# A change to a kernel

A Trainium2 kernel in raw Bass. Each change is traced through the code before it is run; then its result is given, and at the end why.

## The inputs

From the reference program:

~~~python
kernel_name = 'mk_seq_preln_d1_jaxref_r8_fae5c9'
_drawn_inputs = setup_inputs
def setup_inputs(seed: int=0):
    np.random.seed(seed)
    _w = jnp.asarray
    def _L0_attn_setup():
        import math
        import jax, jax.numpy as jnp
        import numpy as np
        B, T, D = (2, 256, 256)
        H = 16
        HD = D // H
        key = jax.random.key(seed)
        k1, k2, k3 = jax.random.split(key, 3)
        x = jax.random.normal(k1, (B, T, D), dtype=jnp.float32)
        w_attn = jax.random.normal(k2, (D, 3 * D), dtype=jnp.float32) * (1.0 / math.sqrt(D))
        w_proj = jax.random.normal(k3, (D, D), dtype=jnp.float32) * (1.0 / math.sqrt(D))
        return {'x': x, 'w_attn': w_attn, 'w_proj': w_proj}
    _L0_attn_in = _L0_attn_setup()
    def _L0_ffn_setup():
        import jax, jax.numpy as jnp
        import numpy as np
        from jax import lax
        H = 256
        I = 128
        E = 32
        K = 4
        SH_I = 256
        EPS = 1e-06
        def _rmsnorm(x, w, eps=EPS):
            var = jnp.mean(jnp.square(x.astype(jnp.float32)), axis=-1, keepdims=True)
            return (x * lax.rsqrt(var + eps)).astype(x.dtype) * w
        key = jax.random.key(seed)
        ks = jax.random.split(key, 8)
        s = lambda d: 1.0 / np.sqrt(d)
        return {'x': jax.random.normal(ks[0], (2, 256, H), jnp.float32), 'norm_w': jnp.ones((H,), jnp.float32), 'router_w': jax.random.normal(ks[1], (E, H), jnp.float32) * s(H), 'w1': jax.random.normal(ks[2], (E, H, 2 * I), jnp.float32) * s(H), 'w2': jax.random.normal(ks[3], (E, I, H), jnp.float32) * s(I), 'sg': jax.random.normal(ks[4], (H, SH_I), jnp.float32) * s(H), 'su': jax.random.normal(ks[5], (H, SH_I), jnp.float32) * s(H), 'sd': jax.random.normal(ks[6], (SH_I, H), jnp.float32) * s(SH_I)}
    _L0_ffn_in = _L0_ffn_setup()
    _d = {'L0_attn_x': _L0_attn_in['x'], 'L0_attn_w_attn': _L0_attn_in['w_attn'], 'L0_attn_w_proj': _L0_attn_in['w_proj'], 'L0_ffn_norm_w': _L0_ffn_in['norm_w'], 'L0_ffn_router_w': _L0_ffn_in['router_w'], 'L0_ffn_w1': _L0_ffn_in['w1'], 'L0_ffn_w2': _L0_ffn_in['w2'], 'L0_ffn_sg': _L0_ffn_in['sg'], 'L0_ffn_su': _L0_ffn_in['su'], 'L0_ffn_sd': _L0_ffn_in['sd']}
    _x0 = _d['L0_attn_x']
    _d['L0_attn_x'] = jax.random.normal(jax.random.fold_in(jax.random.key(seed), 1), (1, 1024, 256), dtype=_x0.dtype)
    del _x0
    return _d
def setup_inputs(seed=0):
    import zlib
    import numpy as np
    out = dict(_drawn_inputs(seed))
    spreads = {'L0_ffn_norm_w': (1.0, 0.2)}
    factors = {}
    for name, (base, spread) in spreads.items():
        noise = np.random.default_rng([zlib.crc32(name.encode()), seed]).standard_normal(out[name].shape)
        drawn = base * np.exp(spread * noise) if base else spread * noise
        out[name] = jnp.asarray(drawn.astype(out[name].dtype))
    for name, factor in factors.items():
        out[name] = (out[name] * factor).astype(out[name].dtype)
    return out
~~~

## The kernel

This version passes the check below. Parts that the changes do not touch are left out, as marked.

~~~python
from contextlib import ExitStack
import concourse.bass as bass
from concourse import mybir
F32 = mybir.dt.float32
F32R = mybir.dt.float32r
BF16 = mybir.dt.bfloat16
I32 = mybir.dt.int32
U32 = mybir.dt.uint32
ALU = mybir.AluOpType
ACT = mybir.ActivationFunctionType
X = mybir.AxisListType.X
P = 128
T, D = 1024, 256
TILES = T // P
DC = D // P
HEADS, HD = 16, 16
QK_SCALE = HD ** -0.5
PARTS = 6
ROWS = 2 + PARTS * HD
VW = HD + 1
EXPERTS, TOPK, INNER = 32, 4, 128
MAX_BLOCKS = (T * TOPK + EXPERTS * (P - 1)) // P
SLOTS = MAX_BLOCKS * P
RING = 4
P_RING = 4
EPS_LN, EPS_RMS = 1e-5, 1e-6
NEG = -1e30
def max_units():
    units, first, last = [], [], []
    for i in range(TILES):
        first.append(len(units))
        width = (i + 1) * P
        w0 = min(width, 512)
        per = 512 // w0
# ... lines 35 to 43 left out
def prob_units():
    units, first = [], []
    for i in range(TILES):
        first.append(len(units))
        per = 2 if i < 4 else 1
        for h in range(0, HEADS, per):
            units.append((i, list(range(h, h + per))))
    return units, first
def layer(nc, x, w_attn, w_proj, norm_w, router_w, w1, w2, sg, su, sd, out):
    A_UNITS, A_FIRST, A_LAST = max_units()
    B_UNITS, B_FIRST = prob_units()
    NB = len(B_UNITS)
    STEPS = NB + 8
# ... lines 57 to 88 left out
    order = [("max_turn", 0)] + [job for jobs in pe_at for job in jobs]
    turn = {job: n for n, job in enumerate(order)}
    ctx = ExitStack()
    with ctx:
        start = nc.sbuf_base + (-nc.sbuf_base) % 64
        end = nc.sbuf_usable_end
        cursor = [start]
        def sb(name, shape, dt, at=None):
            size = int(mybir.dt.size(dt))
            for n in shape[1:]:
                size *= n
            if at is None:
                at = cursor[0]
                cursor[0] += size + (-size) % 64
                assert cursor[0] <= end, (name, cursor[0], end)
            return nc.alloc_sbuf_tensor_at(name, shape, dt, offset=at)
        KB = 1024
        w1_at = cursor[0]
        w1_sb = sb("w1_sb", [P, EXPERTS * DC * D], F32)
        gathered = sb("gathered", [P, TILES * TOPK, D], F32, w1_at)
# ... lines 109 to 115 left out
        ys_sb = sb("ys_sb", [P, RING, D], F32, k_at)
        silu_sb = sb("silu_sb", [P, RING, P], F32, k_at + 4 * KB)
        xs_tok = sb("xs_tok", [P, RING, D], F32, k_at + 16 * KB)
        xs_feat = sb("xs_feat", [P, RING, DC, P], F32, k_at + 20 * KB)
# ... lines 120 to 126 left out
        base = x_sb
        feat_at = cursor[0]
        xn_feat = sb("xn_feat", [P, DC, T], F32)
        h_feat = sb("h_feat", [P, DC, T], F32, feat_at)
        st_at = cursor[0]
        qk_tok = sb("qk_tok", [P, 2, 2 * HEADS, ROWS], BF16)
        rest = sb("rest", [P, 2, 2 * HEADS, HD], F32)
        probs = sb("probs", [P, P_RING, T], F32, st_at)
        onehot = sb("onehot", [P, TILES, TOPK, EXPERTS], F32, st_at)
        slot_of = sb("slot_of", [P, TILES, TOPK, EXPERTS], F32, st_at + 4 * KB)
        below = sb("below", [1, MAX_BLOCKS, EXPERTS], F32, st_at + 8 * KB)
        wa_at = cursor[0]
        wa_sb = sb("wa_sb", [P, DC, 3 * D], F32)
        wp_sb = sb("wp_sb", [P, DC, D], F32)
        sg_sb = sb("sg_sb", [P, DC, D], F32)
        su_sb = sb("su_sb", [P, DC, D], F32)
        sd_sb = sb("sd_sb", [P, DC, D], F32)
        nw_sb = sb("nw_sb", [P, D], F32)
# ... lines 145 to 147 left out
        before_b = sb("before_b", [P, P], BF16)
        ones_b = sb("ones_b", [P, P], BF16)
        future_b = sb("future_b", [P, P], BF16)
        router_sb = sb("router_sb", [EXPERTS, D], F32)
        router_feat = sb("router_feat", [P, DC, EXPERTS], F32)
        powers = sb("powers", [P, 16], F32)
        iota_e = sb("iota_e", [P, EXPERTS], F32)
        iota_b = sb("iota_b", [1, MAX_BLOCKS], F32)
        stats = sb("stats", [P, TILES, 6], F32)
        mean_var = sb("mean_var", [P, TILES, 2], F32)
        var_eps = sb("var_eps", [P, TILES], F32)
        rstd = sb("rstd", [P, TILES], F32)
        row_max = sb("row_max", [P, 2, TILES, HEADS], F32)
        neg_max = sb("neg_max", [HEADS, 2, 2, P], BF16)
# ... lines 162 to 182 left out
        nblk_end = sb("nblk_end", [P, EXPERTS], F32)
        nblk_start = sb("nblk_start", [P, EXPERTS], F32)
        slot_te = sb("slot_te", [P, TILES, EXPERTS], F32, wa_at + KB)
        slot_f = sb("slot_f", [P, TILES * TOPK], F32, wa_at + 5 * KB + 384)
        slot_i = sb("slot_i", [P, TILES * TOPK], I32)
        expert_f = sb("expert_f", [1, MAX_BLOCKS], F32, wa_at + 5 * KB + 512)
        w1_off = sb("w1_off", [1, MAX_BLOCKS], I32)
        w2_off = sb("w2_off", [1, MAX_BLOCKS], I32)
        xs_dram = nc.dram_tensor("xs_dram", [SLOTS, D], F32).ap()
        ys_dram = nc.dram_tensor("ys_dram", [SLOTS, D], F32).ap()
        ps = ctx.enter_context(nc.psum_tensor("ps", [P, 8, 512], F32))
        def sem(name):
            return ctx.enter_context(nc.semaphore(name))
        x_loaded = [sem(f"x_loaded{n}") for n in range(4)]
        wa_loaded, wp_loaded, router_loaded = sem("wa_loaded"), sem("wp_loaded"), sem("router_loaded")
        nw_loaded, shared_loaded = sem("nw_loaded"), sem("shared_loaded")
        w1_loaded, w2_loaded, xs_cleared = sem("w1_loaded"), sem("w2_loaded"), sem("xs_cleared")
# ... lines 200 to 211 left out
        scored, exped, masked, summed = sem("scored"), sem("exped"), sem("masked"), sem("summed")
        sums_cleared, o_copied = sem("sums_cleared"), sem("o_copied")
        misc_made, misc_used = sem("misc_made"), sem("misc_used")
        var_ready, rstd2_ready, h_ready = sem("var_ready"), sem("rstd2_ready"), sem("h_ready")
        base_ready, top_ready, top_exped = sem("base_ready"), sem("top_ready"), sem("top_exped")
        chosen_ready, ranked, slots_ready = sem("chosen_ready"), sem("ranked"), sem("slots_ready")
        offsets_ready = sem("offsets_ready")
        shared_up, shared_silu, shared_ready = sem("shared_up"), sem("shared_silu"), sem("shared_ready")
        shared_down, shared_added = sem("shared_down"), sem("shared_added")
        scattered = sem("scattered")
        xs_loaded = [sem(f"xs_loaded{r}") for r in range(RING)]
        ys_stored = [sem(f"ys_stored{r}") for r in range(RING)]
        xs_turned, xs_ready, gate_up = sem("xs_turned"), sem("xs_ready"), sem("gate_up")
        silu_ready, act_ready, act_turned = sem("silu_ready"), sem("act_ready"), sem("act_turned")
        act_feat_ready, down, ys_ready = sem("act_feat_ready"), sem("down"), sem("ys_ready")
        row_gathered = [sem(f"row_gathered{t}") for t in range(TILES)]
        combined, stored = sem("combined"), sem("stored")
        x_d = x.rearrange("a (t p) d -> p (a t) d", p=P)
        out_d = out.rearrange("a (t p) d -> p (a t) d", p=P)
        def part(j, heads, n, count=1, step=1):
            v = qk_tok[:, j % 2, heads, 2:ROWS].rearrange("p h (s d) -> p h s d", s=PARTS)
            return v[:, :, n:n + (count - 1) * step + 1:step, :]
        queries, keys = slice(0, HEADS), slice(HEADS, 2 * HEADS)
        def over_blocks(engine, step):
            head = 2 * RING - 1
            turns = (MAX_BLOCKS - RING - head) // RING
            for b in range(head):
                step(b, b, b % RING, b // RING)
            with engine.Fori(0, turns) as it:
                for n in range(head, head + RING):
                    step(it * RING + n, n, n % RING, it + n // RING)
            for b in range(head + turns * RING, MAX_BLOCKS + 2):
                step(b, b, b % RING, b // RING)
        block = ctx.enter_context(nc.Block())
        @block.sync
        def _(sp):
            for n in range(4):
                sp.dma_start(x_sb[:, 2 * n:2 * n + 2, :], x_d[:, 2 * n:2 * n + 2, :]).then_inc(x_loaded[n], 16)
            sp.dma_start(router_sb[:, :], router_w).then_inc(router_loaded, 16)
            sp.dma_start(wa_sb[:, :, :], w_attn.rearrange("(c p) n -> p c n", p=P)).then_inc(wa_loaded, 16)
            sp.dma_start(wp_sb[:, :, :], w_proj.rearrange("(c p) n -> p c n", p=P)).then_inc(wp_loaded, 16)
            sp.dma_start(nw_sb[:, :], norm_w.rearrange("(a n) -> a n", a=1).broadcast_to([P, D])).then_inc(nw_loaded, 16)
            for dst, src in ((sg_sb, sg), (su_sb, su), (sd_sb, sd)):
                sp.dma_start(dst[:, :, :], src.rearrange("(c p) n -> p c n", p=P)).then_inc(shared_loaded, 16)
            sp.wait_ge(zeros_ready, 1)
            sp.dma_start(xs_dram.rearrange("(b p) d -> p b d", p=P),
                         zeros[:, :].unsqueeze(1).broadcast_to([P, MAX_BLOCKS, D])).then_inc(xs_cleared, 16)
            w1_v = w1_sb[:, :].rearrange("p (e c n) -> p e c n", e=EXPERTS, c=DC)
            for c in range(DC):
                sp.dma_start(w1_v[:, :, c, :], w1[:, c * P:(c + 1) * P, :].rearrange("e p n -> p e n")).then_inc(w1_loaded, 16)
            for i in range(TILES):
                sp.wait_ge(misc_used, turn["max_turn", i] + 1)
                sp.wait_ge(rows_scored, A_LAST[i] + 1)
                for part in range(2):
                    sp.dma_start(q_stack[part:part + 1, :, i * P:(i + 1) * P],
                                 neg_max[:, i % 2, part, :]).then_inc(max_placed[i % 2], 16)
            sp.wait_ge(summed, NB)
            sp.dma_start(w2_sb[:, :].rearrange("p (e n) -> p e n", e=EXPERTS),
                         w2.rearrange("e p n -> p e n")).then_inc(w2_loaded, 16)
            def load(b, r):
                sp.dma_start(xs_tok[:, r, :], xs_dram[bass.ts(b, P), :]).then_inc(xs_loaded[r], 16)
            sp.wait_ge(scattered, 16 * TILES * TOPK)
            for b in range(RING):
                load(b, b)
            def step(b, n, r, q):
                if n + RING < MAX_BLOCKS:
                    sp.wait_ge(xs_turned, b + 1)
                    load(b + RING, r)
                if n >= 2:
                    r2 = (r - 2) % RING
                    sp.wait_ge(ys_ready, b - 1)
                    sp.dma_start(ys_dram[bass.ts(b - 2, P), :], ys_sb[:, r2, :]).then_inc(ys_stored[r2], 16)
            over_blocks(sp, step)
            for t in range(TILES):
                sp.wait_ge(combined, t + 1)
                sp.dma_start(out_d[:, t, :], base[:, t, :]).then_inc(stored, 16)
            sp.wait_ge(stored, 16 * TILES)
        @block.gpsimd
        def _(pool):
            steps = [0]
            def link(ins):
                steps[0] += 1
                ins.then_inc(pool_step, 1)
                pool.wait_ge(pool_step, steps[0])
# ... lines 296 to 301 left out
            pool.tensor_copy(ident_b[:, :], ident[:, :])
            link(pool.memset(future_b[:, :], 0.0))
            pool.affine_select(out=future_b[:, :], in_=future_b[:, :], compare_op=ALU.is_ge, fill=NEG, base=0,
                               pattern=[[-1, P]], channel_multiplier=1)
            pool.affine_select(out=before_b[:, :], in_=ones_b[:, :], compare_op=ALU.is_gt, fill=0.0, base=0,
                               pattern=[[1, P]], channel_multiplier=-1)
            pool.iota(iota_e[:, :], [[1, EXPERTS]], base=0, channel_multiplier=0, allow_small_or_imprecise_dtypes=True)
            link(pool.iota(iota_b[:, :], [[1, MAX_BLOCKS]], base=0, channel_multiplier=0,
                           allow_small_or_imprecise_dtypes=True))
            pool.memset(v_ext[:, :, :, HD:VW], 1.0).then_inc(consts, 1)
            for g in range(2):
                pool.wait_ge(stats_ready, g + 1)
                pool.tensor_tensor(rstd[:, 4 * g:4 * g + 4], var_eps[:, 4 * g:4 * g + 4], powers[:, 0:4],
                                   ALU.pow).then_inc(rstd_ready, 1)
            both = slice(0, 2 * HEADS)
            for j in range(TILES):
                pool.wait_ge(rest_ready, 2 * (j + 1))
                pool.tensor_copy(part(j, both, 4), rest[:, j % 2, :, :].unsqueeze(2)).then_inc(b_ready, 1)
                pool.wait_ge(b_ready, j + 1)
                pool.tensor_copy(part(j, queries, 3), part(j, queries, 4))
                pool.tensor_copy(part(j, keys, 2), part(j, keys, 4)).then_inc(copies_ready, 1)
            def mask(u):
                i, heads = B_UNITS[u]
                pool.wait_ge(exped, u + 1)
                v = probs[:, u % P_RING, :].rearrange("p (a q) -> p a q", a=2 if len(heads) == 2 else 1)
                v = v[:, :, i * P:(i + 1) * P]
                pool.affine_select(out=v, in_=v, compare_op=ALU.is_ge, fill=0.0, base=0,
                                   pattern=[[0, len(heads)], [1, P]], channel_multiplier=-1).then_inc(masked, 1)
            for u in range(STEPS):
                if u < NB:
                    mask(u)
                for _, i in pool_at[u]:
# ... lines 334 to 339 left out
                    pool.wait_ge(h_ready, i + 1)
                    pool.tensor_tensor(base[:, i, :], x_sb[:, i, :], ln2[:, :], ALU.add).then_inc(base_ready, 1)
                    if i + 1 < TILES:
                        pool.wait_ge(base_ready, i + 1)
            pool.wait_ge(slots_ready, 1)
            pool.wait_ge(xs_cleared, 16)
            for n in range(TILES * TOPK):
                pool.indirect_dma_start(xs_dram, bass.IndirectOffsetOnAxis(slot_i[:, n:n + 1], 0),
                                        h_tok[:, n // TOPK, :], None).then_inc(scattered, 16)
            for r in range(RING):
                pool.wait_ge(ys_stored[r], 16 * len(range(r, MAX_BLOCKS, RING)))
            for n in range(TILES * TOPK):
                pool.indirect_dma_start(gathered[:, n, :], None, ys_dram,
                                        bass.IndirectOffsetOnAxis(slot_i[:, n:n + 1], 0)).then_inc(row_gathered[n // TOPK], 16)
        @block.tensor
        def _(pe):
            pe.wait_ge(consts, 1)
            pe.wait_ge(router_loaded, 16)
            for c in range(DC):
                last = pe.transpose(ps[:, 7, c * EXPERTS:(c + 1) * EXPERTS], router_sb[:, c * P:(c + 1) * P],
                                    ident[0:EXPERTS, 0:EXPERTS])
            last.then_inc(router_turned, 1)
            def turn_xn(j):
                pe.wait_ge(xn_ready, j + 1)
                if j >= 2:
                    pe.wait_ge(xn_feat_ready, j - 1)
                for c in range(DC):
                    last = pe.transpose(ps[:, j % 2, c * P:(c + 1) * P], xn[:, j, c * P:(c + 1) * P], ident[:, :])
                last.then_inc(xn_turned, 1)
# ... lines 369 to 381 left out
            def stack(j):
                pe.wait_ge(copies_ready, j + 1)
                pe.wait_ge(c_ready, 2 * (j + 1))
                for g in range(4):
                    n = 2 * j + g // 2
                    if n:
                        pe.wait_ge(stack_ready[g % 2], n)
                    bank = ps[0:ROWS, 6 + g % 2, :].bitcast(BF16)
                    for h in range(8):
                        last = pe.transpose(bank[:, h * P:(h + 1) * P], qk_tok[:, j % 2, 8 * g + h, :], ident_b[:, :])
                    last.then_inc(stacked[g % 2], 1)
# ... lines 393 to 406 left out
            def score_rows(a):
                i, heads, k0, kw, part, diagonal = A_UNITS[a]
                if a >= 2:
                    pe.wait_ge(row_maxed, a - 1)
                for n, h in enumerate(heads):
                    last = pe.matmul(ps[:, a % 2, n * kw:(n + 1) * kw], q_stack[0:ROWS, h, i * P:(i + 1) * P],
                                     k_stack[0:ROWS, h, k0:k0 + kw], start=True, stop=not diagonal)
                    if diagonal:
                        last = pe.matmul(ps[:, a % 2, (n + 1) * kw - P:(n + 1) * kw], ident_b[:, :], future_b[:, :],
                                         start=False, stop=True)
                last.then_inc(rows_scored, 1)
            def turn_max(i):
                if i >= 4:
                    pe.wait_ge(max_joined, i - 3)
                else:
                    pe.wait_ge(row_maxed, A_LAST[i] + 1)
                return pe.transpose(ps[0:HEADS, 7, 0:P], row_max[:, 0, i, :], ident[:, :])
# ... lines 424 to 498 left out
            pe.wait_ge(shared_loaded, 48)
            pe.wait_ge(row_maxed, len(A_UNITS))
            pe.wait_ge(exped, NB)
            pe.wait_ge(misc_used, len(order))
            def up(n):
                chunk, inner = n // 2, n % 2
                bank = 2 * (n % 3)
                if n >= 3:
                    pe.wait_ge(shared_ready, n - 2)
                for w, b in ((sg_sb, bank), (su_sb, bank + 1)):
                    for c in range(DC):
                        last = pe.matmul(ps[:, b, :], w[:, c, inner * P:(inner + 1) * P],
                                         h_feat[:, c, chunk * 512:(chunk + 1) * 512], start=(c == 0), stop=(c == DC - 1))
                last.then_inc(shared_up, 1)
# ... lines 513 to 527 left out
            for t in range(TILES):
                if t % 4 == 0:
                    pe.wait_ge(shared_ready, 2 * (t // 4) + 2)
                if t >= 2:
                    pe.wait_ge(shared_added, t - 1)
                for c in range(2):
                    last = pe.matmul(ps[:, 6 + t % 2, 0:D], shared_act[:, c, t * P:(t + 1) * P],
                                     sd_sb[:, c, :], start=(c == 0), stop=(c == 1))
                last.then_inc(shared_down, 1)
            pe.wait_ge(w1_loaded, 16 * DC)
            pe.wait_ge(w2_loaded, 16)
            pe.wait_ge(offsets_ready, 1)
            pe.wait_ge(shared_ready, 4)
            def turn_x(b, n, r, q):
                pe.wait_ge(xs_loaded[r], 16 * q + 16)
                for c in range(DC):
                    last = pe.transpose(ps[:, 2 + n % 2, c * P:(c + 1) * P], xs_tok[:, r, c * P:(c + 1) * P], ident[:, :])
                last.then_inc(xs_turned, 1)
            def step(b, n, r, q):
                if n < MAX_BLOCKS:
                    at = pe.value_load(w1_off[0:1, bass.ds(b, 1)], min_val=0, max_val=(EXPERTS - 1) * DC * D)
                    pe.wait_ge(xs_ready, b + 1)
                    for c in range(DC):
                        last = pe.matmul(ps[:, n % 2, 0:D], xs_feat[:, r, c, :], w1_sb[:, bass.ds(at + c * D, D)],
                                         start=(c == 0), stop=(c == DC - 1))
                    last.then_inc(gate_up, 1)
                if 1 <= n <= MAX_BLOCKS:
                    pe.wait_ge(act_ready, b)
                    pe.transpose(ps[:, 4 + (n - 1) % 2, 0:P], act_sb[:, (r - 1) % RING, :], ident[:, :]).then_inc(act_turned, 1)
                if n + 1 < MAX_BLOCKS:
                    turn_x(b + 1, n + 1, (r + 1) % RING, q + int(r == RING - 1))
                if n >= 2:
                    at = pe.value_load(w2_off[0:1, bass.ds(b - 2, 1)], min_val=0, max_val=(EXPERTS - 1) * D)
                    pe.wait_ge(act_feat_ready, b - 1)
                    pe.matmul(ps[:, 6 + n % 2, 0:D], act_feat[:, (r - 2) % RING, :], w2_sb[:, bass.ds(at, D)],
                              start=True, stop=True).then_inc(down, 1)
            turn_x(0, 0, 0, 0)
            over_blocks(pe, step)
        @block.scalar
        def _(act):
            act.wait_ge(router_turned, 1)
            act.activation(router_feat[:, :, :].rearrange("p c e -> p (c e)"), ps[:, 7, 0:DC * EXPERTS],
                           ACT.Copy).then_inc(router_ready, 1)
            def turn_xn_copy(j):
                act.wait_ge(xn_turned, j + 1)
                act.activation(xn_feat[:, :, j * P:(j + 1) * P],
                               ps[:, j % 2, 0:D].rearrange("p (c q) -> p c q", c=DC), ACT.Copy).then_inc(xn_feat_ready, 1)
            turn_xn_copy(0)
            for j in range(TILES + 1):
                if j + 1 < TILES:
                    turn_xn_copy(j + 1)
                if j < TILES:
                    act.wait_ge(qk_made, j + 1)
                    if j == 0:
                        act.wait_ge(stack_consts, 1)
                    if j >= 2:
                        act.wait_ge(stacked[1], 2 * (j - 1))
                    for heads, first, step, scale in ((queries, 0, 1, QK_SCALE), (keys, 1, 2, 1.0)):
                        act.activation(part(j, heads, first, 3, step),
                                       ps[:, 2 + j % 2, heads.start * HD:heads.stop * HD].rearrange(
                                           "p (h d) -> p h d", d=HD).unsqueeze(2).broadcast_to([P, HEADS, 3, HD]),
                                       ACT.Copy, scale=scale).then_inc(a_ready, 1)
                if j:
                    for g, dst in enumerate((q_stack, k_stack)):
                        act.wait_ge(stacked[0], 2 * (j - 1) + g + 1)
                        act.activation(dst[0:ROWS, 0:8, (j - 1) * P:j * P],
                                       ps[0:ROWS, 6, :].bitcast(BF16).rearrange("p (h q) -> p h q", h=8),
                                       ACT.Copy).then_inc(stack_ready[0], 1)
            def exp(u):
                i, heads = B_UNITS[u]
                act.wait_ge(scored, u + 1)
                if u >= P_RING:
                    act.wait_ge(summed, u - P_RING + 1)
                bank = 2 + 2 * (u % 2)
                if len(heads) == 2:
# ... lines 603 to 609 left out
            def job(what, i):
                act.wait_ge(misc_made, turn[what.replace("copy", "turn"), i] + 1)
                dst = y_feat[:, :, :] if what == "y_copy" else h_feat[:, :, i * P:(i + 1) * P]
                act.activation(dst, ps[:, 7, 0:D].rearrange("p (c q) -> p c q", c=DC), ACT.Copy).then_inc(misc_used, 1)
            for u in range(STEPS):
                for i in act_first[u]:
                    act.wait_ge(summed, B_FIRST[i + 1] if i + 1 < TILES else NB)
                    if i:
                        act.wait_ge(misc_made, turn["o_turn", i - 1] + 1)
                    act.activation(o_sb[:, :, :].rearrange("p g q -> p (g q)"), ps[:, 6, :], ACT.Copy).then_inc(o_copied, 1)
                if u < NB:
                    exp(u)
                for what, i in act_at[u]:
                    job(what, i)
            act.wait_ge(top_ready, TILES)
            act.activation(top_e[:, :, :], top_d[:, :, :], ACT.Exp).then_inc(top_exped, 1)
            act.wait_ge(summed, NB)
            for n in range(4):
                chunk, inner = n // 2, n % 2
                act.wait_ge(shared_up, n + 1)
                act.activation(shared_sig[:, inner, chunk * 512:(chunk + 1) * 512], ps[:, 2 * (n % 3), :],
                               ACT.Silu).then_inc(shared_silu, 1)
            def step(b, n, r, q):
                if n < MAX_BLOCKS:
                    act.wait_ge(gate_up, b + 1)
                    act.activation(silu_sb[:, r, :], ps[:, n % 2, 0:P], ACT.Silu).then_inc(silu_ready, 1)
                if n + 1 < MAX_BLOCKS:
                    turn_x_copy(b + 1, n + 1, (r + 1) % RING)
            def turn_x_copy(b, n, r):
                act.wait_ge(xs_turned, b + 1)
                act.activation(xs_feat[:, r, :, :].rearrange("p c q -> p (c q)"), ps[:, 2 + n % 2, 0:D],
                               ACT.Copy).then_inc(xs_ready, 1)
            turn_x_copy(0, 0, 0)
            over_blocks(act, step)
        @block.vector
        def _(dve):
            steps = [0]
            def link(ins):
                steps[0] += 1
                ins.then_inc(dve_step, 1)
                dve.wait_ge(dve_step, steps[0])
            def note(ins):
                steps[0] += 1
                ins.then_inc(dve_step, 1)
            note(dve.memset(qk_tok[:, :, 0:HEADS, 0:2], 0.0))
            dve.memset(qk_tok[:, :, HEADS:2 * HEADS, 0:2], 1.0).then_inc(stack_consts, 1)
            for g in range(2):
# ... lines 657 to 663 left out
                dve.tensor_scalar(var_eps[:, 4 * g:4 * g + 4], mean_var[:, 4 * g:4 * g + 4, 1], EPS_LN, None,
                                  ALU.add).then_inc(stats_ready, 1)
            def normalise(j):
                dve.wait_ge(rstd_ready, j // 4 + 1)
                dve.tensor_scalar(xn[:, j, :], x_sb[:, j, :], mean_var[:, j, 0:1], rstd[:, j:j + 1],
                                  ALU.subtract, ALU.mult).then_inc(xn_ready, 1)
            normalise(0)
            normalise(1)
            for j in range(TILES + 1):
                if j + 2 < TILES:
                    normalise(j + 2)
                if j < TILES:
# ... lines 676 to 678 left out
                    for heads, scale in ((queries, QK_SCALE), (keys, 1.0)):
                        dve.scalar_tensor_tensor(out=rest[:, j % 2, heads, :],
                                                 in0=ps[:, 2 + j % 2, heads.start * HD:heads.stop * HD].rearrange(
                                                     "p (h d) -> p h d", d=HD), scalar=scale,
                                                 in1=qk_tok[:, j % 2, heads, 2 + HD:2 + 2 * HD],
                                                 op0=ALU.mult, op1=ALU.subtract).then_inc(rest_ready, 1)
                    dve.wait_ge(v_made, j + 1)
                    if j == 0:
# ... lines 687 to 705 left out
            def maximum(a):
                i, heads, k0, kw, part, _ = A_UNITS[a]
                dve.wait_ge(rows_scored, a + 1)
                dve.tensor_reduce(row_max[:, part, i, heads[0]:heads[-1] + 1],
                                  ps[:, a % 2, 0:len(heads) * kw].rearrange("p (h k) -> p h k", h=len(heads)),
                                  X, ALU.max).then_inc(row_maxed, 1)
            def job(what, i):
# ... lines 713 to 724 left out
                elif what == "norm":
# ... lines 726 to 730 left out
                    dve.tensor_tensor(y_tok[:, :].rearrange("p (h d) -> p h d", h=HEADS), sums[:, :, 0:HD],
                                      denom[:, :].unsqueeze(2).broadcast_to([P, HEADS, HD]), ALU.mult).then_inc(misc_used, 1)
                elif what == "residual":
                    dve.wait_ge(misc_made, turn["proj", i] + 1)
# ... lines 735 to 744 left out
                    dve.scalar_tensor_tensor(out=var_args[:, i % 2, 1:2], in0=var_args[:, i % 2, 0:1], scalar=EPS_RMS,
                                             in1=var, op0=ALU.mult, op1=ALU.add).then_inc(var_ready, 1)
                elif what == "h":
                    dve.wait_ge(rstd2_ready, i + 1)
                    link(dve.tensor_scalar(h_raw[:, :], x_sb[:, i, :], mean_var2[:, i % 2, 0:1], rstd2[:, i % 2, 1:2],
                                           ALU.subtract, ALU.mult))
                    if i == 0:
                        dve.wait_ge(nw_loaded, 16)
                    dve.tensor_tensor(h_tok[:, i, :], h_raw[:, :], nw_sb[:, :], ALU.mult).then_inc(h_ready, 1)
                    dve.wait_ge(h_ready, i + 1)
                elif what == "top":
# ... lines 756 to 771 left out
                    for a in a_at[u]:
                        maximum(a)
            dve.wait_ge(dve_step, steps[0])
            link(dve.tensor_copy(idx_f[:, :, :], top_i[:, :, 0:TOPK]))
            onehot_v = onehot[:, :, :, :].rearrange("p t k e -> p (t k) e")
            dve.wait_ge(summed, NB)
            link(dve.tensor_tensor(onehot_v, iota_e[:, :].unsqueeze(1).broadcast_to([P, TILES * TOPK, EXPERTS]),
                                   idx_f[:, :, :].rearrange("p t k -> p (t k)").unsqueeze(2).broadcast_to(
                                       [P, TILES * TOPK, EXPERTS]), ALU.is_equal))
            with nc.allow_low_precision(reason="a token chooses an expert once or not: 0 or 1"):
                dve.tensor_reduce(chosen[:, :, :], onehot[:, :, :, :].rearrange("p t k e -> p t e k"),
                                  X, ALU.add).then_inc(chosen_ready, 1)
            dve.wait_ge(ranked, 1)
            counts = ps[:, 6, 256:256 + EXPERTS]
# ... lines 786 to 796 left out
            link(dve.tensor_reduce(slot_f[:, :], slot_of[:, :, :, :].rearrange("p t k e -> p (t k) e"), X, ALU.add))
            dve.tensor_copy(slot_i[:, :], slot_f[:, :]).then_inc(slots_ready, 1)
            def shared(n):
                chunk, inner = n // 2, n % 2
                cols = slice(chunk * 512, (chunk + 1) * 512)
                dve.wait_ge(shared_silu, n + 1)
                dve.tensor_tensor(shared_act[:, inner, cols], shared_sig[:, inner, cols], ps[:, 2 * (n % 3) + 1, :],
                                  ALU.mult).then_inc(shared_ready, 1)
            shared(0)
            dve.wait_ge(base_ready, TILES)
            link(dve.tensor_tensor(below[:, :, :], nblk_end[0:1, :].unsqueeze(1).broadcast_to([1, MAX_BLOCKS, EXPERTS]),
                                   iota_b[:, :].unsqueeze(2).broadcast_to([1, MAX_BLOCKS, EXPERTS]), ALU.is_le))
            link(dve.tensor_reduce(expert_f[:, :], below[:, :, :], X, ALU.add))
            note(dve.tensor_scalar(w1_off[:, :], expert_f[:, :], float(EXPERTS - 1), float(DC * D), ALU.min, ALU.mult))
            dve.tensor_scalar(w2_off[:, :], expert_f[:, :], float(EXPERTS - 1), float(D), ALU.min,
                              ALU.mult).then_inc(offsets_ready, 1)
            for n in range(1, 4):
                shared(n)
            dve.wait_ge(top_exped, 1)
            link(dve.tensor_reduce(top_sum[:, :], top_e[:, :, :], X, ALU.add))
            link(dve.reciprocal(top_sum[:, :], top_sum[:, :]))
            note(dve.tensor_tensor(top_w[:, :, :], top_e[:, :, :],
                                   top_sum[:, :].unsqueeze(2).broadcast_to([P, TILES, TOPK]), ALU.mult))
            for t in range(TILES):
                dve.wait_ge(shared_down, t + 1)
                dve.wait_ge(base_ready, t + 1)
                dve.tensor_tensor(base[:, t, :], base[:, t, :], ps[:, 6 + t % 2, 0:D],
                                  ALU.add).then_inc(shared_added, 1)
            def step(b, n, r, q):
                if 1 <= n <= MAX_BLOCKS:
                    dve.wait_ge(act_turned, b)
                    dve.tensor_copy(act_feat[:, (r - 1) % RING, :], ps[:, 4 + (n - 1) % 2, 0:P]).then_inc(act_feat_ready, 1)
                if n < MAX_BLOCKS:
                    dve.wait_ge(silu_ready, b + 1)
                    dve.tensor_tensor(act_sb[:, r, :], silu_sb[:, r, :], ps[:, n % 2, P:2 * P], ALU.mult).then_inc(act_ready, 1)
                if n >= 2:
                    r2 = (r - 2) % RING
                    dve.wait_ge(down, b - 1)
                    if n - 2 >= RING:
                        dve.wait_ge(ys_stored[r2], 16 * (q if r >= 2 else q - 1))
                    dve.tensor_copy(ys_sb[:, r2, :], ps[:, 6 + n % 2, 0:D]).then_inc(ys_ready, 1)
            over_blocks(dve, step)
            for t in range(TILES):
                dve.wait_ge(row_gathered[t], 16 * TOPK)
                for k in range(TOPK):
                    ins = dve.scalar_tensor_tensor(out=base[:, t, :], in0=gathered[:, TOPK * t + k, :],
                                                   scalar=top_w[:, t, k:k + 1], in1=base[:, t, :],
                                                   op0=ALU.mult, op1=ALU.add)
                    if k < TOPK - 1:
                        link(ins)
                    else:
                        ins.then_inc(combined, 1)
_INS = ["L0_attn_x", "L0_attn_w_attn", "L0_attn_w_proj", "L0_ffn_norm_w", "L0_ffn_router_w", "L0_ffn_w1",
        "L0_ffn_w2", "L0_ffn_sg", "L0_ffn_su", "L0_ffn_sd"]
def kernel(**inputs):
# ... lines 852 to 857 left out
    for name in _INS:
        a = _np.ascontiguousarray(inputs[name])
        arrays[f"in_{name}"] = a
        args.append(nc.dram_tensor(f"in_{name}", a.shape, _mybir.dt.from_np(a.dtype), kind="ExternalInput").ap())
    args.append(nc.dram_tensor("out_x", (1, T, D), F32, kind="ExternalOutput").ap())
# ... lines 863 to 866 left out
~~~

## The check

Each version is built for the chip and then run in the instruction-level simulator with its race detector on. The run must end, and the outputs must be finite and agree with the reference within bounds. A version can fail by a data race, a semaphore race, a deadlock, NaN or inf, wrong values, a read of memory that it has not written, or a refusal by the build. The simulator fills memory that was never written with NaN and refuses most reads of bytes that still belong to an earlier tile.

## Change 1, to the kernel above

~~~diff
--- before.py
+++ after.py
@@ -22,6 +22,7 @@
 MAX_BLOCKS = (T * TOPK + EXPERTS * (P - 1)) // P
 SLOTS = MAX_BLOCKS * P
 RING = 4
+OFF_PAD = 5
 P_RING = 4
 EPS_LN, EPS_RMS = 1e-5, 1e-6
 NEG = -1e30
@@ -135,6 +136,9 @@
         onehot = sb("onehot", [P, TILES, TOPK, EXPERTS], F32, st_at)
         slot_of = sb("slot_of", [P, TILES, TOPK, EXPERTS], F32, st_at + 4 * KB)
         below = sb("below", [1, MAX_BLOCKS, EXPERTS], F32, st_at + 8 * KB)
+        pos_onehot = sb("pos_onehot", [P, TILES * TOPK, P], BF16, st_at)
+        block_onehot = sb("block_onehot", [P, TILES * TOPK, MAX_BLOCKS], BF16, st_at + 8 * KB)
+        block_row = sb("block_row", [P, 2, TILES * TOPK, MAX_BLOCKS], BF16, feat_at)
         wa_at = cursor[0]
         wa_sb = sb("wa_sb", [P, DC, 3 * D], F32)
         wp_sb = sb("wp_sb", [P, DC, D], F32)
@@ -151,8 +155,11 @@
         router_sb = sb("router_sb", [EXPERTS, D], F32)
         router_feat = sb("router_feat", [P, DC, EXPERTS], F32)
         powers = sb("powers", [P, 16], F32)
-        iota_e = sb("iota_e", [P, EXPERTS], F32)
-        iota_b = sb("iota_b", [1, MAX_BLOCKS], F32)
+        iota_row = sb("iota_row", [P, P], F32)
+        iota_e, iota_b = iota_row[:, 0:EXPERTS], iota_row[0:1, 0:MAX_BLOCKS]
+        partition = sb("partition", [P, 1], F32)
+        spare_row = sb("spare_row", [P, MAX_BLOCKS], F32)
+        row_base = sb("row_base", [P, TILES * TOPK], F32)
         stats = sb("stats", [P, TILES, 6], F32)
         mean_var = sb("mean_var", [P, TILES, 2], F32)
         var_eps = sb("var_eps", [P, TILES], F32)
@@ -186,10 +193,13 @@
         slot_f = sb("slot_f", [P, TILES * TOPK], F32, wa_at + 5 * KB + 384)
         slot_i = sb("slot_i", [P, TILES * TOPK], I32)
         expert_f = sb("expert_f", [1, MAX_BLOCKS], F32, wa_at + 5 * KB + 512)
-        w1_off = sb("w1_off", [1, MAX_BLOCKS], I32)
-        w2_off = sb("w2_off", [1, MAX_BLOCKS], I32)
+        w_off = sb("w_off", [1, OFF_PAD + MAX_BLOCKS + RING], I32)
+        place = sb("place", [P, 2, TILES * TOPK], I32)
+        place_f = sb("place_f", [P, 2, TILES * TOPK], F32)
+        unused = sb("unused", [P, MAX_BLOCKS], F32)
+        row_i = sb("row_i", [P, MAX_BLOCKS], I32)
         xs_dram = nc.dram_tensor("xs_dram", [SLOTS, D], F32).ap()
-        ys_dram = nc.dram_tensor("ys_dram", [SLOTS, D], F32).ap()
+        pair_dram = nc.dram_tensor("pair_dram", [T * TOPK + SLOTS, D], F32).ap()
         ps = ctx.enter_context(nc.psum_tensor("ps", [P, 8, 512], F32))
         def sem(name):
             return ctx.enter_context(nc.semaphore(name))
@@ -215,7 +225,8 @@
         var_ready, rstd2_ready, h_ready = sem("var_ready"), sem("rstd2_ready"), sem("h_ready")
         base_ready, top_ready, top_exped = sem("base_ready"), sem("top_ready"), sem("top_exped")
         chosen_ready, ranked, slots_ready = sem("chosen_ready"), sem("ranked"), sem("slots_ready")
-        offsets_ready = sem("offsets_ready")
+        offsets_ready, places_ready, places_scaled = sem("offsets_ready"), sem("places_ready"), sem("places_scaled")
+        rows_found, rows_ready = sem("rows_found"), sem("rows_ready")
         shared_up, shared_silu, shared_ready = sem("shared_up"), sem("shared_silu"), sem("shared_ready")
         shared_down, shared_added = sem("shared_down"), sem("shared_added")
         scattered = sem("scattered")
@@ -256,9 +267,9 @@
             sp.wait_ge(zeros_ready, 1)
             sp.dma_start(xs_dram.rearrange("(b p) d -> p b d", p=P),
                          zeros[:, :].unsqueeze(1).broadcast_to([P, MAX_BLOCKS, D])).then_inc(xs_cleared, 16)
-            w1_v = w1_sb[:, :].rearrange("p (e c n) -> p e c n", e=EXPERTS, c=DC)
+            w1_v = w1_sb[:, :].rearrange("p (c e n) -> p c e n", e=EXPERTS, c=DC)
             for c in range(DC):
-                sp.dma_start(w1_v[:, :, c, :], w1[:, c * P:(c + 1) * P, :].rearrange("e p n -> p e n")).then_inc(w1_loaded, 16)
+                sp.dma_start(w1_v[:, c, :, :], w1[:, c * P:(c + 1) * P, :].rearrange("e p n -> p e n")).then_inc(w1_loaded, 16)
             for i in range(TILES):
                 sp.wait_ge(misc_used, turn["max_turn", i] + 1)
                 sp.wait_ge(rows_scored, A_LAST[i] + 1)
@@ -277,11 +288,13 @@
                 if n + RING < MAX_BLOCKS:
                     sp.wait_ge(xs_turned, b + 1)
                     load(b + RING, r)
-                if n >= 2:
-                    r2 = (r - 2) % RING
-                    sp.wait_ge(ys_ready, b - 1)
-                    sp.dma_start(ys_dram[bass.ts(b - 2, P), :], ys_sb[:, r2, :]).then_inc(ys_stored[r2], 16)
             over_blocks(sp, step)
+            for r in range(RING):
+                sp.wait_ge(ys_stored[r], 16 * len(range(r, MAX_BLOCKS, RING)))
+            for t in range(TILES):
+                sp.dma_start(gathered[:, TOPK * t:TOPK * (t + 1), :],
+                             pair_dram[TOPK * t * P:TOPK * (t + 1) * P, :].rearrange("(k p) d -> p k d", p=P)
+                             ).then_inc(row_gathered[t], 16)
             for t in range(TILES):
                 sp.wait_ge(combined, t + 1)
                 sp.dma_start(out_d[:, t, :], base[:, t, :]).then_inc(stored, 16)
@@ -305,8 +318,11 @@
                                pattern=[[-1, P]], channel_multiplier=1)
             pool.affine_select(out=before_b[:, :], in_=ones_b[:, :], compare_op=ALU.is_gt, fill=0.0, base=0,
                                pattern=[[1, P]], channel_multiplier=-1)
-            pool.iota(iota_e[:, :], [[1, EXPERTS]], base=0, channel_multiplier=0, allow_small_or_imprecise_dtypes=True)
-            link(pool.iota(iota_b[:, :], [[1, MAX_BLOCKS]], base=0, channel_multiplier=0,
+            pool.iota(iota_row[:, :], [[1, P]], base=0, channel_multiplier=0, allow_small_or_imprecise_dtypes=True)
+            pool.iota(partition[:, :], [[0, 1]], base=0, channel_multiplier=1, allow_small_or_imprecise_dtypes=True)
+            pool.iota(spare_row[:, :], [[P, MAX_BLOCKS]], base=T * TOPK + P, channel_multiplier=1,
+                      allow_small_or_imprecise_dtypes=True)
+            link(pool.iota(row_base[:, :], [[P, TILES * TOPK]], base=P, channel_multiplier=0,
                            allow_small_or_imprecise_dtypes=True))
             pool.memset(v_ext[:, :, :, HD:VW], 1.0).then_inc(consts, 1)
             for g in range(2):
@@ -346,11 +362,11 @@
             for n in range(TILES * TOPK):
                 pool.indirect_dma_start(xs_dram, bass.IndirectOffsetOnAxis(slot_i[:, n:n + 1], 0),
                                         h_tok[:, n // TOPK, :], None).then_inc(scattered, 16)
-            for r in range(RING):
-                pool.wait_ge(ys_stored[r], 16 * len(range(r, MAX_BLOCKS, RING)))
-            for n in range(TILES * TOPK):
-                pool.indirect_dma_start(gathered[:, n, :], None, ys_dram,
-                                        bass.IndirectOffsetOnAxis(slot_i[:, n:n + 1], 0)).then_inc(row_gathered[n // TOPK], 16)
+            pool.wait_ge(rows_ready, 1)
+            for b in range(MAX_BLOCKS):
+                pool.wait_ge(ys_ready, b + 1)
+                pool.indirect_dma_start(pair_dram, bass.IndirectOffsetOnAxis(row_i[:, b:b + 1], 0),
+                                        ys_sb[:, b % RING, :], None).then_inc(ys_stored[b % RING], 16)
         @block.tensor
         def _(pe):
             pe.wait_ge(consts, 1)
@@ -534,6 +550,15 @@
                     last = pe.matmul(ps[:, 6 + t % 2, 0:D], shared_act[:, c, t * P:(t + 1) * P],
                                      sd_sb[:, c, :], start=(c == 0), stop=(c == 1))
                 last.then_inc(shared_down, 1)
+            table = ps[:, 4, 0:MAX_BLOCKS]
+            pe.wait_ge(shared_ready, 4)
+            pe.wait_ge(places_ready, 3)
+            pe.wait_ge(places_scaled, 1)
+            for n in range(TILES * TOPK):
+                for half in range(2):
+                    last = pe.matmul(table, pos_onehot[:, n, :], block_row[:, half, n, :], start=(n + half == 0),
+                                     stop=(n + half == TILES * TOPK))
+            last.then_inc(rows_found, 1)
             pe.wait_ge(w1_loaded, 16 * DC)
             pe.wait_ge(w2_loaded, 16)
             pe.wait_ge(offsets_ready, 1)
@@ -543,12 +568,20 @@
                 for c in range(DC):
                     last = pe.transpose(ps[:, 2 + n % 2, c * P:(c + 1) * P], xs_tok[:, r, c * P:(c + 1) * P], ident[:, :])
                 last.then_inc(xs_turned, 1)
+            offsets = [pe.alloc_register(f"offset{n}") for n in range(2 * RING)]
+            def group(b):
+                pe.load(offsets, w_off[0:1, bass.ds(b - RING + OFF_PAD, 2 * RING)])
+            def offset(back):
+                return pe.snap(offsets[RING + back], min_val=0, max_val=(EXPERTS - 1) * D)
             def step(b, n, r, q):
+                g = (r - (RING - 1)) % RING
+                if g == 0:
+                    group(b)
                 if n < MAX_BLOCKS:
-                    at = pe.value_load(w1_off[0:1, bass.ds(b, 1)], min_val=0, max_val=(EXPERTS - 1) * DC * D)
+                    at = offset(g)
                     pe.wait_ge(xs_ready, b + 1)
                     for c in range(DC):
-                        last = pe.matmul(ps[:, n % 2, 0:D], xs_feat[:, r, c, :], w1_sb[:, bass.ds(at + c * D, D)],
+                        last = pe.matmul(ps[:, n % 2, 0:D], xs_feat[:, r, c, :], w1_sb[:, bass.ds(at + c * EXPERTS * D, D)],
                                          start=(c == 0), stop=(c == DC - 1))
                     last.then_inc(gate_up, 1)
                 if 1 <= n <= MAX_BLOCKS:
@@ -557,11 +590,12 @@
                 if n + 1 < MAX_BLOCKS:
                     turn_x(b + 1, n + 1, (r + 1) % RING, q + int(r == RING - 1))
                 if n >= 2:
-                    at = pe.value_load(w2_off[0:1, bass.ds(b - 2, 1)], min_val=0, max_val=(EXPERTS - 1) * D)
+                    at = offset(g - 2)
                     pe.wait_ge(act_feat_ready, b - 1)
                     pe.matmul(ps[:, 6 + n % 2, 0:D], act_feat[:, (r - 2) % RING, :], w2_sb[:, bass.ds(at, D)],
                               start=True, stop=True).then_inc(down, 1)
             turn_x(0, 0, 0, 0)
+            group(-1)
             over_blocks(pe, step)
         @block.scalar
         def _(act):
@@ -629,6 +663,8 @@
                 act.wait_ge(shared_up, n + 1)
                 act.activation(shared_sig[:, inner, chunk * 512:(chunk + 1) * 512], ps[:, 2 * (n % 3), :],
                                ACT.Silu).then_inc(shared_silu, 1)
+            act.wait_ge(places_ready, 2)
+            act.activation(block_row[:, 1, :, :], block_onehot[:, :, :], ACT.Copy, scale=partition[:, 0:1]).then_inc(places_scaled, 1)
             def step(b, n, r, q):
                 if n < MAX_BLOCKS:
                     act.wait_ge(gate_up, b + 1)
@@ -775,7 +811,7 @@
             link(dve.tensor_copy(idx_f[:, :, :], top_i[:, :, 0:TOPK]))
             onehot_v = onehot[:, :, :, :].rearrange("p t k e -> p (t k) e")
             dve.wait_ge(summed, NB)
-            link(dve.tensor_tensor(onehot_v, iota_e[:, :].unsqueeze(1).broadcast_to([P, TILES * TOPK, EXPERTS]),
+            link(dve.tensor_tensor(onehot_v, iota_e.unsqueeze(1).broadcast_to([P, TILES * TOPK, EXPERTS]),
                                    idx_f[:, :, :].rearrange("p t k -> p (t k)").unsqueeze(2).broadcast_to(
                                        [P, TILES * TOPK, EXPERTS]), ALU.is_equal))
             with nc.allow_low_precision(reason="a token chooses an expert once or not: 0 or 1"):
@@ -805,13 +841,29 @@
             shared(0)
             dve.wait_ge(base_ready, TILES)
             link(dve.tensor_tensor(below[:, :, :], nblk_end[0:1, :].unsqueeze(1).broadcast_to([1, MAX_BLOCKS, EXPERTS]),
-                                   iota_b[:, :].unsqueeze(2).broadcast_to([1, MAX_BLOCKS, EXPERTS]), ALU.is_le))
+                                   iota_b.unsqueeze(2).broadcast_to([1, MAX_BLOCKS, EXPERTS]), ALU.is_le))
             link(dve.tensor_reduce(expert_f[:, :], below[:, :, :], X, ALU.add))
-            note(dve.tensor_scalar(w1_off[:, :], expert_f[:, :], float(EXPERTS - 1), float(DC * D), ALU.min, ALU.mult))
-            dve.tensor_scalar(w2_off[:, :], expert_f[:, :], float(EXPERTS - 1), float(D), ALU.min,
+            link(dve.memset(w_off[:, :], 0))
+            dve.tensor_scalar(w_off[:, OFF_PAD:OFF_PAD + MAX_BLOCKS], expert_f[:, :], float(EXPERTS - 1), float(D), ALU.min,
                               ALU.mult).then_inc(offsets_ready, 1)
-            for n in range(1, 4):
-                shared(n)
+            shared(1)
+            link(dve.tensor_scalar(place[:, 0, :], slot_i[:, :], P - 1, None, ALU.bitwise_and))
+            link(dve.tensor_scalar(place[:, 1, :], slot_i[:, :], 7, None, ALU.arith_shift_right))
+            link(dve.tensor_copy(place_f[:, :, :], place[:, :, :]))
+            pairs = TILES * TOPK
+            dve.tensor_tensor(pos_onehot[:, :, :], iota_row[:, :].unsqueeze(1).broadcast_to([P, pairs, P]),
+                              place_f[:, 0, :].unsqueeze(2).broadcast_to([P, pairs, P]),
+                              ALU.is_equal).then_inc(places_ready, 1)
+            shared(2)
+            dve.tensor_tensor(block_onehot[:, :, :],
+                              iota_row[:, 0:MAX_BLOCKS].unsqueeze(1).broadcast_to([P, pairs, MAX_BLOCKS]),
+                              place_f[:, 1, :].unsqueeze(2).broadcast_to([P, pairs, MAX_BLOCKS]),
+                              ALU.is_equal).then_inc(places_ready, 1)
+            shared(3)
+            dve.wait_ge(places_ready, 2)
+            dve.tensor_tensor(block_row[:, 0, :, :], block_onehot[:, :, :],
+                              row_base[:, :].unsqueeze(2).broadcast_to([P, pairs, MAX_BLOCKS]),
+                              ALU.mult).then_inc(places_ready, 1)
             dve.wait_ge(top_exped, 1)
             link(dve.tensor_reduce(top_sum[:, :], top_e[:, :, :], X, ALU.add))
             link(dve.reciprocal(top_sum[:, :], top_sum[:, :]))
@@ -822,6 +874,12 @@
                 dve.wait_ge(base_ready, t + 1)
                 dve.tensor_tensor(base[:, t, :], base[:, t, :], ps[:, 6 + t % 2, 0:D],
                                   ALU.add).then_inc(shared_added, 1)
+            dve.wait_ge(rows_found, 1)
+            table = ps[:, 4, 0:MAX_BLOCKS]
+            link(dve.scalar_tensor_tensor(out=unused[:, :], in0=table, scalar=float(P), in1=spare_row[:, :],
+                                          op0=ALU.is_lt, op1=ALU.mult))
+            dve.scalar_tensor_tensor(out=row_i[:, :], in0=table, scalar=-float(P), in1=unused[:, :],
+                                     op0=ALU.add, op1=ALU.add).then_inc(rows_ready, 1)
             def step(b, n, r, q):
                 if 1 <= n <= MAX_BLOCKS:
                     dve.wait_ge(act_turned, b)
@@ -837,7 +895,7 @@
                     dve.tensor_copy(ys_sb[:, r2, :], ps[:, 6 + n % 2, 0:D]).then_inc(ys_ready, 1)
             over_blocks(dve, step)
             for t in range(TILES):
-                dve.wait_ge(row_gathered[t], 16 * TOPK)
+                dve.wait_ge(row_gathered[t], 16)
                 for k in range(TOPK):
                     ins = dve.scalar_tensor_tensor(out=base[:, t, :], in0=gathered[:, TOPK * t + k, :],
                                                    scalar=top_w[:, t, k:k + 1], in1=base[:, t, :],
~~~

### Trace

1. Hunks in order.
- `OFF_PAD = 5`.
- `pos_onehot`, `block_onehot` at `st_at`, and `block_row` at `feat_at`.
- `iota_row` replaces `iota_e` and `iota_b`; `partition`, `spare_row`, `row_base` are new.
- `w_off` replaces `w1_off` and `w2_off`; `place`, `place_f`, `unused`, `row_i` are new; `pair_dram` replaces `ys_dram`.
- New semaphores: `places_ready`, `places_scaled`, `rows_found`, `rows_ready`.
- `w1_sb` layout becomes (c e n).
- SP loses the `ys` stores and gains eight gather DMAs.
- Pool gains iotas, and scatters `ys_sb` by `row_i` instead of gathering.
- PE builds `table` in bank 4 and loads offsets in groups of eight registers.
- ACT writes `block_row[:, 1]`.
- DVE builds one-hots, `block_row[:, 0]` and `row_i`, with the `shared` calls interleaved.
- `row_gathered` is waited at 16.

2. Constants. `MAX_BLOCKS` is (4096 + 4064)//128 = 63, `SLOTS` 8064. In `over_blocks`, head is 7 and turns is 52//4 = 13, so the loop covers b = 7..58 and the tail 59..64.

3. Do the grouped offsets name the right block? `group(b)` loads `w_off[b+1 : b+9]`, so register j holds block b-4+j and `offset(back)` gives block base+back.
- `group(-1)` reads 0..7; at b=0, g = (0-3)%4 = 1, which gives block 0.
- At b=2, g=3 and `offset(1)` is block 0 for the second matmul. At b=3, `group(3)` reads 4..11; `offset(0)` is block 3 and `offset(-2)` block 1.
- The loop starts at n=7, r=3, so each trip reloads before use; n=10 has g=3, block base+3.
- At b=59 r=3 reloads. At b=63 `group` reads 64..71 and `w_off` has 5+63+4 = 72 entries. At b=64, g=1, `offset(-1)` is block 62.
Indices close. `memset(w_off)` is linked before the slice write, so the pads are written.

4. Do offsets match the weights? The largest is 31*256 = 7936; for c=1 it adds 8192, ending at 16384, exactly the width of `w1_sb`. The load view `w1_v[:, c, :, :]` has the same order. Registers are turned into values by `snap` after each reload, in PE program order. Whether the builder takes a register list in `pe.load` is not settled by any printed line.

5. Do the aliases overwrite live bytes?
- `pos_onehot` is 32*128*2 = 8192 B over `onehot` and `slot_of`. The last printed reader is the linked reduce into `slot_f`, on DVE itself. `probs` users ended at `dve.wait_ge(summed, NB)`.
- `block_onehot`, 4032 B at +8 KiB, covers `below`, whose reduce into `expert_f` is linked first. It ends at 12320 B, inside the 16384 B of `probs`.
- `block_row` is 8064 B over the 8192 B `h_feat`. The `up` matmuls read `h_feat` last. ACT writes after `shared_up` 4; DVE writes after `shared(3)`, which waits `shared_silu` 4, itself after `shared_up` 4. Both writers follow all reads.

6. Is `slot_i` safe to read for `place`? Its copy increments only `slots_ready`, and the Trainium skill (Vector engine) warns that the pipeline drain does not protect a same-engine read-after-write. Three linked operations follow it in DVE's in-order queue before the read (`below`, `expert_f`, `memset`), each waited on for completion. The later completion covers the copy. `place`, then `place_f`, are linked too, and `dve.wait_ge(places_ready, 2)` covers `block_onehot` before the product reads it.

7. Constants from Pool: `partition`, `spare_row` and `row_base` precede or are the linked iota, then `consts` is raised. ACT sees it through `router_turned`; DVE through waits on PE work such as `ranked`. They are written before any read.

8. Values of the table. For token q, pair column n, slot position p and block b, the matmuls sum `128 + 128n` and `q`. The first term is a multiple of 128 up to 4096 and the second is at most 127, both exact in BF16. At most one pair owns a slot. `start` is true only at n=0, half=0; `stop` only at n=31, half=1. That gives one accumulation group in bank 4.
Used slots give table-128 = 128n+q. Empty slots give 0-128+4224+128b+p = 4096+128b+p, at most 12159, and `pair_dram` has 12160 rows. Rows in one scatter are distinct, as the skill's DMA page requires. The gather `(k p) d -> p k d` from row 4t*128 puts pair 4t+k in `gathered[:, 4t+k]`, and every such row was written.

9. Can bank 4 collide? `up(2)` uses banks 4 and 5; ACT reads 4 and DVE reads 5. PE waits `shared_ready` 4 before `table`, which follows both reads. DVE reads `table` after `rows_found`. The next PE write to bank 4 is the transpose at n=1, which waits `act_ready` 1; that increment comes from a DVE operation behind `row_i` in its queue. Closed by `pe.wait_ge(act_ready, b)`.

10. Deadlock? PE waits `shared_added` in its down loop; DVE reaches those adds after `shared(3)`, its own `places_ready`, and `top_exped`, all raised without needing the down loop. PE then waits `places_ready` 3 and `places_scaled` 1; ACT raises the latter after `shared_up` 4 and `places_ready` 2. DVE then waits `rows_found`, with nothing on PE behind it. Pool waits `rows_ready`, having issued every `scattered` DMA earlier, so SP's loads do not hang on it.

11. Ring of `ys_sb`. Pool scatters block b after `ys_ready` b+1 and increments `ys_stored[b % 4]`. DVE refills block 4's slot only at `ys_stored[0]` 16, so two DMAs never share that semaphore in flight. SP finally waits 16*16 for r=0..2 and 16*15 for r=3, matching 63 blocks.
`gathered` overlays `w1_sb`. The full `ys_stored` follows `ys_ready`, then `down`, behind all PE reads of `w1_sb`. Each `row_gathered[t]` gets one DMA, so 16 is right.

12. SP's remaining step: loads run for n+4 < 63, and in the loop b+4 reaches 62. Slot reuse is guarded by `xs_turned`. Tail trips are empty.

13. Operand legality. Pool touches only SBUF and DRAM. `scalar_tensor_tensor` takes one PSUM and one SBUF tensor; `row_i` is exact in fp32 before becoming I32. The integer mask and shift read I32 and write I32. ACT takes a `[P, 1]` fp32 scale, which the skill's ScalarE page allows. New SBUF is roughly 1.4 KiB net; the total cannot be formed from the printed lines.

14. No fault found. The riskiest access is `block_row` over `h_feat`, closed by `act.wait_ge(shared_up, n + 1)` and by `shared(3)`; next is `table` in bank 4, closed by `shared_ready` 4 and `act_ready`. The residue is builder acceptance of the register load and of the Copy with a pointer scale. The forecast is a pass.

Verdict before the run: it passes the check (chance of passing: 83 in 100).

### Result

The version passed the check.

## Why change 1 passed

A near version failed with a data race:

~~~text
RaceCondition: Single-core race (core 0)
WRITE(pair_dram) without proper synchronization with prior op WRITE(pair_dram) that updates ys_stored0 to 16, but this WRITE only waited on ys_stored0 >= 0. Both are SDMA packets (numbered per (queue, engine) ring, over the whole run, in the order their producers registered them): prior is packet #32 on SWDGE queue 0 (qPoolDynamic) engine 15; current is packet #34 on SWDGE queue 0 (qPoolDynamic) engine 15: same ring (engine 15), but no packet from #32 up to (not including) #34 carries DMB or WB, and a bit on the later packet itself orders nothing before it. Remedy: DMB or WB on the earlier pac [cut]
[cut]
~~~

From that version to this one (the hunks that bear on the fault; one other is left out):

~~~diff
--- before.py
+++ after.py
@@ -159,5 +159,5 @@
         iota_e, iota_b = iota_row[:, 0:EXPERTS], iota_row[0:1, 0:MAX_BLOCKS]
         partition = sb("partition", [P, 1], F32)
-        spare_row = sb("spare_row", [P, 1], F32)
+        spare_row = sb("spare_row", [P, MAX_BLOCKS], F32)
         row_base = sb("row_base", [P, TILES * TOPK], F32)
         stats = sb("stats", [P, TILES, 6], F32)
@@ -199,7 +199,6 @@
         unused = sb("unused", [P, MAX_BLOCKS], F32)
         row_i = sb("row_i", [P, MAX_BLOCKS], I32)
-        row_now = sb("row_now", [P, RING], I32)
         xs_dram = nc.dram_tensor("xs_dram", [SLOTS, D], F32).ap()
-        pair_dram = nc.dram_tensor("pair_dram", [T * TOPK + P, D], F32).ap()
+        pair_dram = nc.dram_tensor("pair_dram", [T * TOPK + SLOTS, D], F32).ap()
         ps = ctx.enter_context(nc.psum_tensor("ps", [P, 8, 512], F32))
         def sem(name):
@@ -322,5 +321,5 @@
             pool.iota(iota_row[:, :], [[1, P]], base=0, channel_multiplier=0, allow_small_or_imprecise_dtypes=True)
             pool.iota(partition[:, :], [[0, 1]], base=0, channel_multiplier=1, allow_small_or_imprecise_dtypes=True)
-            pool.iota(spare_row[:, :], [[0, 1]], base=T * TOPK + P, channel_multiplier=1,
+            pool.iota(spare_row[:, :], [[P, MAX_BLOCKS]], base=T * TOPK + P, channel_multiplier=1,
                       allow_small_or_imprecise_dtypes=True)
             link(pool.iota(row_base[:, :], [[P, TILES * TOPK]], base=P, channel_multiplier=0,
@@ -365,13 +364,8 @@
                                         h_tok[:, n // TOPK, :], None).then_inc(scattered, 16)
             pool.wait_ge(rows_ready, 1)
-            def step(b, n, r, q):
-                if n >= 2:
-                    r2 = (r - 2) % RING
-                    pool.wait_ge(ys_ready, b - 1)
-                    pool.tensor_copy(row_now[:, r2:r2 + 1], row_i[:, bass.ds(b - 2, 1)]).then_inc(row_picked, 1)
-                    pool.wait_ge(row_picked, b - 1)
-                    pool.indirect_dma_start(pair_dram, bass.IndirectOffsetOnAxis(row_now[:, r2:r2 + 1], 0),
-                                            ys_sb[:, r2, :], None).then_inc(ys_stored[r2], 16)
-            over_blocks(pool, step)
+            for b in range(MAX_BLOCKS):
+                pool.wait_ge(ys_ready, b + 1)
+                pool.indirect_dma_start(pair_dram, bass.IndirectOffsetOnAxis(row_i[:, b:b + 1], 0),
+                                        ys_sb[:, b % RING, :], None).then_inc(ys_stored[b % RING], 16)
         @block.tensor
         def _(pe):
@@ -883,5 +877,6 @@
             dve.wait_ge(rows_found, 1)
             table = ps[:, 4, 0:MAX_BLOCKS]
-            link(dve.tensor_scalar(unused[:, :], table, float(P), spare_row[:, 0:1], ALU.is_lt, ALU.mult))
+            link(dve.scalar_tensor_tensor(out=unused[:, :], in0=table, scalar=float(P), in1=spare_row[:, :],
+                                          op0=ALU.is_lt, op1=ALU.mult))
             dve.scalar_tensor_tensor(out=row_i[:, :], in0=table, scalar=-float(P), in1=unused[:, :],
                                      op0=ALU.add, op1=ALU.add).then_inc(rows_ready, 1)
~~~

The place most likely to break was `pair_dram`: 63 scatters in which nothing makes one wait for the previous one. `pool.wait_ge(ys_ready, b + 1)` orders each after its input and, through DVE's `ys_stored` wait before it refills a ring slot, after scatter b-4; nothing orders it after the three scatters between. Used slots own distinct rows 128n+q below 4096. Empty slots are kept apart by `pool.iota(spare_row[:, :], [[P, MAX_BLOCKS]], base=T * TOPK + P` and the matching `scalar_tensor_tensor`: block b, partition p gets 4096+128b+p, at most 12159, inside 4096+8064 = 12160 rows.

The near version had `spare_row` as `[P, 1]`, so empty slot p of every block went to row 4096+p. The message reports two `WRITE(pair_dram)` packets, the later having waited only on `ys_stored0 >= 0`; the one that raises `ys_stored0` to 16 is block 0's, and the later one is from blocks 1 to 3, since block 4's follows that count through `ys_ready`. The message names no row, but used slots own distinct rows, so only a spare row can be written by both. The rewritten Pool loop adds no wait between scatters, so separate addresses are what removed the overlap.

Deciding rule: writes by unordered DMAs must not overlap. The message and the Trainium skill's DMA page agree that a shared ring does not order them. No run shows the chip's result.

The trace in hindsight. Step 8 decided it by computing 4096+128b+p and the 12160-row bound, but tested only "Rows in one scatter are distinct". Rows across scatters, the near version's fault, were never asked about, and step 14 named `block_row` as riskiest instead.

Step 5 is false in "It ends at 12320 B": 8192 + 32·63·2 = 12224. It also says `block_onehot` "covers `below`": 4032 B overlap only half of its 8064 B. Neither changes the conclusion. Its claim about the last `h_feat` readers rests partly on lines not printed.

The pass settles, for the builder and simulator, the two doubts left in steps 4 and 14: the register-list `pe.load` and the Copy with a pointer scale.

To carry over. When a change turns stores into indirect scatters that do not wait for one another, check that destination rows, filler rows for empty slots included, are distinct across all scatters in flight and not only within one.
